# A change to a kernel

A Trainium2 kernel in raw Bass. Each change is traced through the code before it is run; then its result is given, and at the end why.

## The inputs

From the reference program:

~~~python
kernel_name = 'mk_prb_d1_jaxref_r8_3d8673'
~~~

The reference program's inputs, by name, type and shape:

~~~text
L0_attn_x: float32 [2, 1024, 256]
L0_attn_qkv_w: float32 [16, 48]
L0_attn_conv_w0: float32 [8, 1, 3, 3]
L0_attn_conv_b0: float32 [8]
L0_attn_conv_w1: float32 [8, 1, 3, 3]
L0_attn_conv_b1: float32 [8]
L0_attn_proj_w: float32 [16, 16]
L0_attn_proj_b: float32 [16]
L0_attn_ln_w: float32 [16]
L0_attn_ln_b: float32 [16]
L0_ffn_gate_weight: float32 [16, 256]
L0_ffn_e_score_correction_bias: float32 [16]
L0_ffn_gate_proj: float32 [16, 176, 256]
L0_ffn_up_proj: float32 [16, 176, 256]
L0_ffn_down_proj: float32 [16, 256, 176]
L0_ffn_shared_gate_w: float32 [352, 256]
L0_ffn_shared_up_w: float32 [352, 256]
L0_ffn_shared_down_w: float32 [256, 352]
~~~

## The kernel

This version passes the check below. Parts that the changes do not touch are left out, as marked.

~~~python
from contextlib import ExitStack
import concourse.bass as bass
from concourse import mybir
F32 = mybir.dt.float32
F32R = mybir.dt.float32r
I32 = mybir.dt.int32
ALU = mybir.AluOpType
ACT = mybir.ActivationFunctionType
AX = mybir.AxisListType
P = 128
B = 2
ROWS = 1024
H = 256
KT = H // P
T = B * ROWS
C = 16
TOK = H // C
WIN = 8
HD = C // 2
NE = 16
TOP = 6
I = 176
# ... lines 23 to 25 left out
BT = T // NBLK
# ... lines 27 to 33 left out
NT = T * TOP // P + NE - 1
RT = NT + 1
# ... lines 36 to 44 left out
WINDOW_OPS = (41, 41, 41, 41)
AHEAD = 16
SENT_BY = 32
MARKS = (5, 9, 12, 14, 15, 16)
PARTS = 7
READY = {0: MARKS[0] * TOP, MARKS[0] * TOP - NE + 1: MARKS[1] * TOP, MARKS[1] * TOP - NE + 1: TOK * TOP}
DONE = {first: min(mark * TOP + NE - 1, NT) for first, mark in zip((0,) + MARKS[1:], MARKS[1:])}
C_QKV, C_PROJ, C_GATE = 0, 3 * C, 4 * C
C_ROW = C_GATE + KT * NE
R_BIAS, R_LNW, R_LNB, R_PB, R_CW, R_CB = 0, NE, NE + C, NE + 2 * C, NE + 3 * C, NE + 3 * C + 6 * HD
# ... lines 55 to 79 left out
FETCHES = tuple((first, last, k) for first, last in GROUPS for k in range(TOP))
# ... lines 81 to 88 left out
def fetched(n):
    return sum(last - first for first, last, _ in (FETCHES[m] for m in range(n + 1) if place_of(m) == place_of(n)))
# ... lines 91 to 112 left out
def build(nc, x, wall, wexp, consts, out):
    ctx = ExitStack()
    with ctx:
# ... lines 116 to 124 left out
        def sem(name):
            return ctx.enter_context(nc.semaphore(name))
        xn_dram = nc.dram_tensor("xn_dram", [T, H], F32).ap()
        xs_dram = nc.dram_tensor("xs_dram", [NT * P, XW], F32).ap()
        y_dram = nc.dram_tensor("y_dram", [NT * P, H], F32).ap()
# ... lines 130 to 183 left out
        wrec_at = cursor[0]
        wrec = at("wrec", [P, NE * REC])
        after_w, cursor[0] = cursor[0], wrec_at + TAIL * REC * 4
        sil_at = cursor[0]
        sil = at("sil", [P, 2, BT])
        in_lo = at("in_lo", [P, 2, BT], F32R, sil_at)
        tri = at("tri", [P, P], F32R)
        all1 = at("all1", [P, P], F32R)
        selm = at("selm", [P, (TOK + len(MARKS)) * NE], F32R)
        ediag = at("ediag", [P, P], F32R)
        whole = at("whole", [P, (len(MARKS) + 1) * NE], I32)
        assert cursor[0] <= after_w, cursor[0] - after_w
        cursor[0] = after_w
        assert cursor[0] <= 229344, cursor[0]
        guA = [ctx.enter_context(nc.psum_tensor(f"gate{i}", [P, BT], F32)) for i in range(2)]
        guB = [ctx.enter_context(nc.psum_tensor(f"up{i}", [P, BT], F32)) for i in range(2)]
        ps_y = ctx.enter_context(nc.psum_tensor("ps_y", [P, TILES * H], F32))
        misc = [ctx.enter_context(nc.psum_tensor(f"misc{i}", [P, 512], F32)) for i in range(2)]
        x_in = [sem(f"x_in{i}") for i in range(len(XCHUNKS))]
        cst_in, xn_out = sem("cst_in"), sem("xn_out")
        first_zeros, more_zeros = sem("first_zeros"), sem("more_zeros")
        xn_in, out_sp, out_act, w_in, tail_in = sem("xn_in"), sem("out_sp"), sem("out_act"), sem("w_in"), sem("tail_in")
        raw_in = [sem(f"raw_in{i}") for i in range(SHARED)]
        sent = [sem(f"sent{i}") for i in range(LANES)]
        xg_in = [sem(f"xg_in{i}") for i in range(RING)]
        put = [sem(f"put{i}") for i in range(YRING)]
        got = [sem(f"got{i}") for i in range(PLACES)]
        added = sem("added")
        masks, zeros, gen, stat = sem("masks"), sem("zeros"), sem("gen"), sem("stat")
        rstd_ok, shift_ok, xn_ok = sem("rstd_ok"), sem("shift_ok"), sem("xn_ok")
        proj_ok, gw_ok, blk_ok, tp, hi_ok, lo_ok = sem("proj_ok"), sem("gw_ok"), sem("blk_ok"), sem("tp"), sem("hi_ok"), sem("lo_ok")
        logit_ps, sig_in, sig_ok = sem("logit_ps"), sem("sig_in"), sem("sig_ok")
        qkv_ps, qkv_ok, qkv_odd = sem("qkv_ps"), sem("qkv_ok"), sem("qkv_odd")
        tables, tri_ok, sel_ok, prefix_ps, ediag_ok, erow_ps, rows_ok = (
            sem("tables"), sem("tri_ok"), sem("sel_ok"), sem("prefix_ps"), sem("ediag_ok"), sem("erow_ps"), sem("rows_ok"))
        slots_ok, weights_ok, norm_ok = sem("slots_ok"), sem("weights_ok"), sem("norm_ok")
        wsplit_hi, wsplit_lo = sem("wsplit_hi"), sem("wsplit_lo")
# ... lines 221 to 229 stand in the diff
        row = cst[:, C_ROW:CONSTS]
        begins = sc[:, 0:5 * (PARTS + 1) * NE].rearrange("p (n e) -> p n e", n=5)
        seg = sc[:, HD * P - TOK * NE:]
        xw = xrow[:, :].rearrange("p (c w) -> p c w", w=XW)
        attT = qkv[:, 0:4096].rearrange("p (m h r) -> p m h r", h=2, m=16)
        Z = qkv[:, 4096:8192]
        xn2 = qkv[:, 8192:12288]
        SC, VAL, PAIR, GS, GR, BEAT, EIGHT, SUM, ONE, TWO = 0, 256, 512, 896, 960, 1024, 1280, 1408, 1536, 1792
        MORE, SAME, COUNT = 512, 768, 1024
        prodf = prod[:, :, :].rearrange("p a b -> p (a b)")
        def area(a, n):
            return prodf[:, a:a + n]
        def ce(a):
            return area(a, 256).rearrange("p (c e) -> p c e", e=NE)
        def lane_runs():
            return [(slice(32 * a + b, 32 * a + 32, 2), b, slice(a, 64, 4)) for a in range(4) for b in range(B)]
        def by_lane(table, b, r):
            return table[ROWS * b:ROWS * (b + 1), :].rearrange("(c r) w -> r c w", c=C)[r]
        places = [gat[:, i, :] for i in range(FEW - 1)] + [spare[:, :], sc[:, 0:WIDE * H]] + [prod[:, i, H:H + WIDE * H] for i in range(2)]
        def bank(n):
            return (misc[1][:, :], ps_y[:, 0:2 * H], ps_y[:, 2 * H:4 * H])[n % 3]
        def job_bank(n):
            if FIRST_JOBS <= n < EARLY_JOBS:
                return misc[1][:, :]
            if n < FIRST_JOBS:
                return (misc[1][:, :], ps_y[:, 0:2 * H], ps_y[:, 2 * H:4 * H])[n]
            return (misc[1][:, :], misc[0][:, :], ps_y[:, 0:2 * H], ps_y[:, 2 * H:4 * H])[n % 4]
        def qkv_home(bt, i, jh, br):
            c0 = (bt * 2 + br) * COMBO
            home = qkv[:, c0:c0 + COMBO].rearrange("p (t d k) -> p t d k", t=3, d=HD)
# ... lines 260 to 265 stand in the diff
                    engine.wait_ge(lane, 16 * len(range(i, n, LANES)))
        def zero_tiles(engine, t0, t1, done):
            engine.dma_start(xs_dram[t0 * P:t1 * P, :].rearrange("(t p) w -> p t w", p=P),
                             zrow[:, :].unsqueeze(1).to_broadcast([P, t1 - t0, XW])).then_inc(done, 16)
        def zeros_left(engine):
            engine.wait_ge(first_zeros, 16)
            engine.wait_ge(more_zeros, 16 * ((NT - DONE[0]) // ZT))
        def load_x(engine, n, b_of):
            c0, c1 = XCHUNKS[n]
            for run, b, r in lane_runs():
                if b == b_of:
                    engine.dma_start(yacc[run, c0 * H:c1 * H].rearrange("p (c w) -> p c w", w=H),
                                     x[b].rearrange("(c r) w -> r c w", c=C)[r, c0:c1, :]).then_inc(x_in[n], 16)
        def store_out(engine, i, b, done):
            c0, c1 = OUT_CHUNKS[i]
            engine.wait_ge(norm_ok, (c1 - 1) // TILES + 1)
            engine.wait_ge(added, TOP * sum(first < c1 for first, _ in GROUPS))
            for run, b_of, r in lane_runs():
                if b_of == b:
                    engine.dma_start(out[b].rearrange("(c r) w -> r c w", c=C)[r, c0:c1, :],
                                     yacc[run, c0 * H:c1 * H].rearrange("p (c w) -> p c w", w=H)).then_inc(done, 16)
        block = ctx.enter_context(nc.Block())
        @block.sync
        def _(sp):
            for n in range(len(XCHUNKS)):
                load_x(sp, n, 0)
                if n == 0:
                    sp.dma_start(raw[:, 0, :], wall[0]).then_inc(raw_in[0], 16)
                if n == 1:
                    sp.dma_start(cst[:, :], consts).then_inc(cst_in, 16)
            for m in (1, 2):
                sp.dma_start(raw[:, m, :], wall[m]).then_inc(raw_in[m], 16)
            sp.wait_ge(zeros, 1)
            zero_tiles(sp, 0, DONE[0], first_zeros)
            for e in range(TAIL):
                sp.dma_start(wrec[:, e * REC:(e + 1) * REC], wexp[:, e * REC:(e + 1) * REC]).then_inc(w_in, 16)
            for n, t in enumerate(range(DONE[0], NT, ZT)):
                sp.wait_ge(m_ok, ZEROS_AT + n * (UNITS - ZEROS_AT) // ((NT - DONE[0]) // ZT))
                zero_tiles(sp, t, t + ZT, more_zeros)
            sp.wait_ge(d_ok, UNITS)
            sp.wait_ge(erow_ps, 1)
            sp.wait_ge(rows_ok, 2)
            sp.wait_ge(weights_ok, 1)
            sp.wait_ge(m_ok, UNITS)
            sp.dma_start(wrec[:, TAIL * REC:], wexp[:, TAIL * REC:]).then_inc(tail_in, 16)
            sp.wait_ge(qkv_ps, QKV_JOBS - WIN)
            def load_tile(t):
                if t in READY:
                    landed(sp, sent, READY[t])
                if t >= RING:
                    sp.wait_ge(mid_ok, t - RING + 1)
                sp.dma_start(xg[:, t % RING, :], xs_dram[t * P:(t + 1) * P, :]).then_inc(xg_in[t % RING], 16)
            def store_tile(t):
                sp.wait_ge(y_sb, t + 1)
# ... lines 320 to 330 stand in the diff
                if XN_AT <= t < XN_AT + 2 * 4:
                    sp.wait_ge(attx_ok, 16)
                    sp.wait_ge(xn_out, 16 * 8)
                    run, b, r = lane_runs()[t - XN_AT]
                    sp.dma_start(xn2[run, :], xn_dram[ROWS * b:ROWS * (b + 1), :].rearrange("(k m) w -> k (m w)", m=TOK)[r]
                                 ).then_inc(xn_in, 16)
            for i in range(len(OUT_CHUNKS)):
                store_out(sp, i, 0, out_sp)
            sp.wait_ge(out_sp, 16 * 4 * len(OUT_CHUNKS))
            for i in range(YRING):
                sp.wait_ge(put[i], 16 * len(range(i, NT, YRING)))
        @block.gpsimd
        def _(pool):
            nc.gpsimd.memset(ident[:, :], 0.0).then_inc(gen, 1)
            nc.gpsimd.memset(mask8[:, :], 1.0).then_inc(gen, 1)
            nc.gpsimd.memset(expo[:, :], -0.5).then_inc(gen, 1)
            nc.gpsimd.memset(zrow[:, :], 0.0).then_inc(zeros, 1)
            pool.wait_ge(gen, 3)
            nc.gpsimd.affine_select(out=ident[:, :], in_=ident[:, :], compare_op=ALU.not_equal, fill=1.0, base=0,
                                    pattern=[[-1, P]], channel_multiplier=1).then_inc(masks, 1)
            nc.gpsimd.affine_select(out=mask8[:, :], in_=mask8[:, :], compare_op=ALU.is_ge, fill=0.0, base=0,
                                    pattern=[[-C, WIN]], channel_multiplier=1).then_inc(gen, 1)
            pool.wait_ge(gen, 4)
            nc.gpsimd.affine_select(out=mask8[:, :], in_=mask8[:, :], compare_op=ALU.is_ge, fill=0.0, base=C - 1,
                                    pattern=[[C, WIN]], channel_multiplier=-1).then_inc(masks, 1)
            def power(q):
                c0, c1 = XCHUNKS[q]
                pool.wait_ge(stat, q + 1)
                nc.gpsimd.tensor_tensor(rstd[:, c0:c1], mv[:, c0:c1, 1], expo[:, 0:c1 - c0], ALU.pow).then_inc(rstd_ok, 1)
                pool.wait_ge(rstd_ok, q + 1)
                nc.gpsimd.tensor_tensor(mv[:, c0:c1, 0], mv[:, c0:c1, 0], rstd[:, c0:c1], ALU.mult).then_inc(shift_ok, 1)
            def split_lo(m):
                pool.wait_ge(wsplit_hi, m + 1)
                nc.gpsimd.tensor_tensor(w_lo[:, m, :], raw[:, m, :], w_hi[:, m, :].bitcast(F32), ALU.subtract
                                        ).then_inc(wsplit_lo, 1)
            def split_hi(m):
                pool.wait_ge(raw_in[m], 16)
# ... lines 368 to 391 left out
            for n in range(TOK * TOP):
# ... lines 393 to 395 left out
                if n == MARKS[1] * TOP:
                    pool.wait_ge(more_zeros, 16 * ((NT - DONE[0]) // ZT))
# ... lines 398 to 400 left out
                if (n - PACED) * 3 // 5 > 0:
                    pool.wait_ge(mid_ok, (n - PACED) * 3 // 5)
# ... lines 403 to 409 left out
            for n, (first, last, k) in enumerate(FETCHES):
# ... lines 411 to 416 left out
                for c in range(first, last):
# ... lines 418 to 422 left out
        def _(act):
# ... lines 424 to 435 left out
            def qkv_store(n):
# ... lines 437 to 439 left out
                for br in range(2):
                    last = nc.scalar.activation(qkv_home(bt, i, jh, br), src[:, br], ACT.Copy)
                last.then_inc(qkv_ok, 1)
# ... lines 443 to 451 left out
                if u >= 2:
                    act.wait_ge(d_ok, u - 1)
                act.wait_ge(m_ok, u + 1)
                nc.scalar.activation(in_hi[:, u % 2, :], sil[:, u % 2, :], ACT.Copy).then_inc(ihi_ok, 1)
            load_x(act, 0, 1)
            act.wait_ge(zeros, 1)
            nc.scalar.activation(idle[:, :], zrow[:, 0:1], ACT.Copy)
            for n in range(1, len(XCHUNKS)):
                load_x(act, n, 1)
            norm(0)
            norm(1)
            high(0)
            split_hi(0)
            for n in range(2, VISITS):
                norm(n)
                high(n - 1)
            high(VISITS - 1)
            act.wait_ge(sig_in, 1)
            nc.scalar.activation(area(SC, 256), area(SC, 256), ACT.Sigmoid).then_inc(sig_ok, 1)
            for u in range(UNITS):
                first, second, last = late_jobs(u - 2)
                for n in first:
                    qkv_store(n)
                if u >= UNITS - 2:
                    hi(u - 1)
                silu(u)
                if 0 < u < UNITS - 2:
                    hi(u - 1)
                for n in range(FIRST_JOBS) if u == 1 else second + last:
                    qkv_store(n)
            hi(UNITS - 1)
            act.wait_ge(d_ok, UNITS)
            zeros_left(act)
            act.wait_ge(rows_ok, 2)
            for n in range(EARLY_JOBS, QKV_JOBS):
                if not on_vector(n):
                    qkv_store(n)
# ... lines 489 to 510 stand in the diff
                    act.wait_ge(qkv_ps, QKV_JOBS)
                nc.scalar.activation(y_s[:, t % YRING, :], ps_y[:, t % 2 * 2 * H:t % 2 * 2 * H + H], ACT.Copy).then_inc(y_sb, 1)
            def late_step(t):
                for b, piece in ATTX_AT.get(t, ()):
                    bt, br = divmod(b, 2)
                    if (b, piece) == (0, 0):
                        act.wait_ge(xn_out, 16 * 8)
                        landed(act, sent, TOK * TOP)
                    act.wait_ge(att_ok, b + 1)
                    src = qkv[:, b * COMBO:b * COMBO + HD * P]
                    dst = xrow[:, bt * 2048:(bt + 1) * 2048].rearrange("p (i j r d) -> p r d i j", i=WIN, j=16, r=2)[:, br]
                    if br == 0:
                        src = src.rearrange("p (d i j) -> p d i j", d=HD, i=WIN)
                    else:
                        src = src.rearrange("p (d j i) -> p d i j", d=HD, i=WIN)
                    some = slice(2 * piece, 2 * piece + 2)
                    nc.scalar.activation(dst[:, some], src[:, some], ACT.Copy).then_inc(attx_ok, 1)
                for j in TRANSPOSES_AT.get(t, ()):
                    bt, i = divmod(j, WIN)
                    act.wait_ge(at_ps, j + 1)
                    for l in range(2):
                        src = misc[j % 2][:, 0:2 * P].rearrange("p (h c a l) -> p l h c a", h=2, a=4, l=2)[:, l]
                        dst = qkv[:, 0:4096].rearrange("p (v a h l e c b) -> p v e b l h c a", v=4, a=4, h=2, l=2, e=2, b=B
                                                       )[:, i % 4, i // 4, bt, l]
                        last_copy = nc.scalar.activation(dst, src, ACT.Identity, bias=row[:, R_CB:R_CB + 1])
                    last_copy.then_inc(at_sb, 1)
                if t == NORM_AT:
                    act.wait_ge(var_ok, 1)
                    nc.scalar.activation(prod[:, 0, 0:2 * P], mx[:, :, :].rearrange("p h t -> p (h t)"), ACT.Sqrt).then_inc(dev_ok, 1)
                for j in PROJECTIONS_AT.get(t, ()):
                    act.wait_ge(z_ps, j + 1)
                    nc.scalar.activation(xrow[:, j * 512:(j + 1) * 512], misc[j % 2][:, :], ACT.Square).then_inc(sq_ok, 1)
            act.wait_ge(qkv_ps, QKV_JOBS - WIN)
# ... lines 544 to 550 stand in the diff
                    middle(t - 2)
# ... lines 552 to 559 stand in the diff
            for i in range(len(OUT_CHUNKS)):
                store_out(act, i, 1, out_act)
            act.wait_ge(out_act, 16 * 4 * len(OUT_CHUNKS))
        @block.tensor
        def _(pe):
            pe.wait_ge(masks, 1)
            for _ in range(WARM_UP):
                nc.tensor.matmul(guA[0][:, 0:P], ident[:, :], ident[:, :], start=True, stop=True)
            def transposes(n):
                if n >= 3:
                    pe.wait_ge(lo_ok, n - 2)
                pe.wait_ge(xn_ok, 2 * n + 2)
                for i in range(2):
                    for k in range(KT):
                        o = (i * KT + k) * P
                        last = nc.tensor.transpose(bank(n)[:, o:o + P], xw[:, 2 * n + i, k * P:(k + 1) * P], ident[:, :])
                last.then_inc(tp, 1)
            def gate_logits(n):
                pe.wait_ge(lo_ok, n + 1)
                pe.wait_ge(gw_ok, 1)
                for c in (2 * n, 2 * n + 1):
                    for q, (xs, k) in enumerate((xs, k) for xs in (xT_hi, xT_lo) for k in range(KT)):
                        last = nc.tensor.matmul(misc[0][:, c * 2 * NE:(c + 1) * 2 * NE], xs[:, k, c * P:(c + 1) * P], gw[:, k, :],
                                                start=(q == 0), stop=(q == 3))
                last.then_inc(logit_ps, 1)
            def qkv_job(n):
                bt, i, jh = job(n)
                if n == 0:
                    pe.wait_ge(blk_ok, 1)
                    pe.wait_ge(lo_ok, VISITS)
                if n < FIRST_JOBS:
                    before = -1
                elif n < EARLY_JOBS:
                    before = n - 1 if n > FIRST_JOBS else 0
                else:
                    before = n - 4 if n >= EARLY_JOBS + 4 else EARLY_JOBS - 1
                if n == EARLY_JOBS + 1:
                    pe.wait_ge(rows_ok, 2)
# ... lines 598 to 604 left out
                for q, (xs, ws) in enumerate(((xT_hi, blk_hi), (xT_lo, blk_hi), (xT_hi, blk_lo))):
                    last = nc.tensor.matmul(job_bank(n)[:, 0:3 * C * WIN], xs[:, jh, 2 * i + bt:T:16], ws[:, :], start=(q == 0), stop=(q == 2))
                last.then_inc(qkv_ps, 1)
            def prefix():
# ... lines 609 to 617 left out
                for s in range(1, TOK):
                    last = nc.tensor.matmul(misc[0][:, s * NE:wide], all1[:, :], selm[:, 0:wide - s * NE], start=False,
                                            stop=(s == TOK - 1), skip_group_check=True)
                last.then_inc(prefix_ps, 1)
# ... lines 622 to 625 left out
            def gate_up(u, between):
# ... lines 627 to 631 left out
                for a, (ps, done) in enumerate(((guA[u % 2], g_ps), (guB[u % 2], u_ps))):
                    for k in range(KT):
                        w0 = (a * KT + k) * P
                        for q, (ws, xs) in enumerate(((w_hi, xT_hi), (w_hi, xT_lo), (w_lo, xT_hi))):
                            last = nc.tensor.matmul(ps[:, :], ws[:, tile, w0:w0 + P], xs[:, k, b * BT:(b + 1) * BT],
                                                    start=(k == 0 and q == 0), stop=(k == KT - 1 and q == 2))
                    last.then_inc(done, 1)
                    for n in late_jobs(between)[a]:
                        qkv_job(n)
            def down(u):
                tile, b = u % SHARED, u // SHARED
                first, final = tile == 0, tile == SHARED - 1
                if first and b:
                    pe.wait_ge(y_ok, b)
                if u == 0:
                    pe.wait_ge(lo_ok, VISITS)
                    pe.wait_ge(qkv_ok, FIRST_JOBS)
                if u < LO_POOL:
                    pe.wait_ge(ilo_ok, u + 1)
                else:
                    pe.wait_ge(ilo_dve, u + 1 - LO_POOL)
                for t in range(TILES):
                    for q, (xs, ws) in enumerate(((in_hi, w_hi), (in_hi, w_lo), (in_lo, w_hi))):
                        last = nc.tensor.matmul(ps_y[:, t * H:(t + 1) * H], xs[:, u % 2, t * P:(t + 1) * P],
                                                ws[:, tile, UP:WTILE], start=(first and q == 0 and t % 2 == 0),
                                                stop=(final and q == 2), skip_group_check=True)
                last.then_inc(d_ok, 1)
            for n in range(VISITS):
                transposes(n)
                if n >= 2:
                    gate_logits(n - 2)
            gate_logits(VISITS - 2)
            gate_logits(VISITS - 1)
            gate_up(0, -1)
            gate_up(1, -1)
            for n in range(FIRST_JOBS):
                qkv_job(n)
            prefix()
            for s in range(UNITS):
                if s + 2 < UNITS:
                    gate_up(s + 2, s)
                down(s)
                for n in late_jobs(s)[2]:
                    qkv_job(n)
                if s == ROWS_AT:
                    expert_rows()
            def columns(t):
                pe.wait_ge(xg_in[t % RING], 16 * (t // RING + 1))
                if t >= 2:
# ... lines 681 to 687 stand in the diff
                    pe.wait_ge(mid_ok, t - 1)
# ... lines 689 to 712 stand in the diff
                if j >= 2:
                    pe.wait_ge(at_sb, j - 1)
                for h in range(2):
                    a0 = bt * 2048 + i * 256 + h * P
                    last = nc.tensor.transpose(misc[j % 2][:, h * P:(h + 1) * P], xrow[:, a0:a0 + P], ident[:, :])
                last.then_inc(at_ps, 1)
            def project(j):
                if j == 0:
                    pe.wait_ge(proj_ok, 1)
                    pe.wait_ge(at_sb, 16)
                if j >= 2:
                    pe.wait_ge(z_sb, j - 1)
                nc.tensor.matmul(misc[j % 2][:, :], ones[:, :], prow[:, :].unsqueeze(1).to_broadcast([2, 4, P]),
                                 start=True, stop=False, skip_group_check=True)
                for c in range(4):
                    last = nc.tensor.matmul(misc[j % 2][:, c * P:(c + 1) * P], attT[:, 2 * j + c // 2, c % 2], pblk[:, :],
                                            start=False, stop=True, skip_group_check=True)
                last.then_inc(z_ps, 1)
            pe.wait_ge(rows_ok, 2)
            sets = [[pe.alloc_register(f"w_of{s}_{i}") for i in range(4)] for s in range(2)]
            held = {}
# ... lines 734 to 757 stand in the diff
                    project(j)
        @block.vector
        def _(dve):
            mine = Tally()
            def do(ins):
                ins.then_inc(step, 1)
                mine.add()
            def settle(but=0):
                dve.wait_ge(step, mine.value() - but)
            def tt(o, a, b, op, but=0):
                settle(but)
                do(nc.vector.tensor_tensor(o, a, b, op))
            def norms(q):
                c0, c1 = XCHUNKS[q]
                dve.wait_ge(x_in[q], 16 * 8)
                for j in range(c0, c1):
                    do(nc.vector.bn_stats(stats[:, j, :], yacc[:, j * H:(j + 1) * H]))
                settle()
                for j in range(c0, c1):
                    do(nc.vector.bn_aggr(mv[:, j, :], stats[:, j, :]))
                settle()
                do(nc.vector.tensor_scalar(mv[:, c0:c1, 0], mv[:, c0:c1, 0], -1.0, None, ALU.mult))
                nc.vector.tensor_scalar_add(mv[:, c0:c1, 1], mv[:, c0:c1, 1], LN_EPS).then_inc(stat, 1)
            def low(n):
                dve.wait_ge(hi_ok, n + 1)
                wide = slice(2 * n * P, (2 * n + 2) * P)
                nc.vector.tensor_tensor(xT_lo[:, :, wide].rearrange("p k (c l) -> p c k l", c=2),
                                        bank(n).rearrange("p (c k l) -> p c k l", c=2, k=KT),
                                        xT_hi[:, :, wide].bitcast(F32).rearrange("p k (c l) -> p c k l", c=2), ALU.subtract
                                        ).then_inc(lo_ok, 1)
            def gate_weights():
                dve.wait_ge(cst_in, 16)
                gate = cst[:, C_GATE:C_GATE + KT * NE].rearrange("p (k e) -> p k e", k=KT)
                do(nc.vector.tensor_copy(gw[:, :, 0:NE], gate))
                settle()
                nc.vector.tensor_tensor(gw[:, :, NE:2 * NE], gate, gw[:, :, 0:NE].bitcast(F32), ALU.subtract).then_inc(gw_ok, 1)
            def qkv_weights():
# ... lines 795 to 860 left out
            def routing():
# ... lines 862 to 933 left out
                later = slice(2 * NE, (PARTS + 1) * NE)
                tt(work[:, later], shift[:, later], shift[:, NE:PARTS * NE], ALU.subtract)
# ... lines 936 to 939 left out
                do(nc.vector.tensor_scalar(work[:, later], work[:, later], float(P), None, ALU.mult))
# ... lines 941 to 1006 left out
            def y_sum(b):
                dve.wait_ge(d_ok, SHARED * (b + 1))
                for j in range(TILES):
                    c = TILES * b + j
                    acc = yacc[:, c * H:(c + 1) * H]
                    last = nc.vector.scalar_tensor_tensor(acc, ps_y[:, j * H:(j + 1) * H], row[:, R_LNB + c:R_LNB + c + 1], acc,
                                                          ALU.add, ALU.add)
                    if j + 1 < TILES:
                        do(last)
                last.then_inc(y_ok, 1)
# ... lines 1017 to 1024 left out
            def qkv_store(n):
# ... lines 1026 to 1028 left out
                for br in range(2):
                    last = nc.vector.tensor_copy(qkv_home(bt, i, jh, br), src[:, br])
                last.then_inc(qkv_odd, 1)
            def keys(ap, d):
                return ap.rearrange("p (d w k) -> p d k w", d=HD, k=WIN)[:, d]
            def attention():
                kwq = "p (k w q) -> p k w q"
                for b in range(2 * B):
# ... lines 1037 to 1071 left out
                    taps = row[:, R_CW:R_CW + 6 * HD].rearrange("p (r t d) -> p r t d", r=2, t=3)[:, br]
                    v3, q3, p3 = (a.rearrange("p (d w t) -> p d w t", d=HD, t=WIN) for a in (vv, q, prod[:, 0, :]))
                    v2, q2, p2 = (a.rearrange("p d w t -> p d (w t)") for a in (v3, q3, p3))
                    tt(q2, v2, taps[:, 1].unsqueeze(2).to_broadcast([P, HD, P]), ALU.mult)
                    yield
                    for t, (o, i) in ((0, (slice(1, 8), slice(0, 7))), (2, (slice(0, 7), slice(1, 8)))):
                        tt(p2, v2, taps[:, t].unsqueeze(2).to_broadcast([P, HD, P]), ALU.mult)
                        yield
                        tt(q3[:, :, :, o], q3[:, :, :, o], p3[:, :, :, i], ALU.add)
                        yield
                    dve.wait_ge(exp_ok, b + 1)
                    settle()
                    do(nc.vector.tensor_reduce(rs, st, AX.X, ALU.add))
                    yield
                    settle()
                    do(nc.vector.reciprocal(rs, rs))
                    yield
                    tt(sk, sk, rs.unsqueeze(1).to_broadcast([P, WIN, P]), ALU.mult)
                    yield
                    def value(n, but):
                        pk = sk[:, n].rearrange("p (w q) -> p w q", q=WIN)
                        vk = vv.rearrange("p (d w k) -> p k d w", d=HD, k=WIN)[:, n]
                        tt(prod[:, n % 2, :].rearrange("p (d w q) -> p d w q", d=HD, q=WIN),
                           pk.unsqueeze(1).to_broadcast([P, HD, 16, WIN]), vk.unsqueeze(3).to_broadcast([P, HD, 16, WIN]),
                           ALU.mult, but)
                    for n in range(0, WIN, 2):
                        value(n, 1 if n else 0)
                        yield
                        value(n + 1, 1)
                        yield
                        tt(q, q, prod[:, 0, :], ALU.add, 1)
                        yield
                        settle()
                        if n + 2 < WIN:
                            do(nc.vector.tensor_tensor(q, q, prod[:, 1, :], ALU.add))
                        else:
                            nc.vector.tensor_tensor(q, q, prod[:, 1, :], ALU.add).then_inc(att_ok, 1)
                        yield
# ... lines 1110 to 1132 stand in the diff
            Zt = Z.rearrange("p (t c) -> p t c", c=C)
            var = mx[:, :, :].rearrange("p h t -> p (h t)")
            dev, newton = prod[:, 0, 0:2 * P], prod[:, 1, 0:2 * P]
            def projected(j):
                dve.wait_ge(sq_ok, j + 1)
                nc.vector.tensor_tensor(Zt[:, 32 * j:32 * j + 32, :], misc[j % 2][:, :].rearrange("p (t c) -> p t c", c=C),
                                        row[:, R_LNW:R_LNW + C].unsqueeze(1).to_broadcast([P, 32, C]), ALU.mult).then_inc(z_sb, 1)
                do(nc.vector.tensor_reduce(var[:, 32 * j:32 * j + 32],
                                           xrow[:, j * 512:(j + 1) * 512].rearrange("p (t c) -> p t c", c=C), AX.X, ALU.add))
            def normalise():
                settle()
                nc.vector.tensor_scalar(var, var, 1.0 / C, LN_EPS, ALU.mult, ALU.add).then_inc(var_ok, 1)
                yield
                dve.wait_ge(dev_ok, 1)
                do(nc.vector.reciprocal(dev, dev))
                yield
                tt(newton, dev, dev, ALU.mult)
                tt(newton, newton, var, ALU.mult)
                yield
                settle()
                do(nc.vector.tensor_scalar(newton, newton, -0.5, 1.5, ALU.mult, ALU.add))
                tt(dev, dev, newton, ALU.mult)
                yield
                dve.wait_ge(z_sb, 8)
                dve.wait_ge(xn_in, 16 * 8)
                xt = xn2.rearrange("p (t c) -> p t c", c=C)
                for b in range(NBLK):
                    some = slice(TILES * b, TILES * b + TILES)
                    part = Zt[:, :, some]
                    acc = yacc[:, b * 1024:(b + 1) * 1024].rearrange("p (c t) -> p c t", c=TILES)
                    tt(part, part, dev.unsqueeze(2).to_broadcast([P, 2 * P, TILES]), ALU.mult)
                    yield
                    tt(part, part, xt[:, :, some], ALU.add)
                    yield
                    settle()
                    dve.wait_ge(added, sums.value())
                    nc.vector.tensor_tensor(acc, acc, part.rearrange("p t c -> p c t"), ALU.add).then_inc(norm_ok, 1)
# ... lines 1170 to 1172 left out
            def add_results(n):
                first, last, _ = FETCHES[n]
                acc = yacc[:, first * H:last * H]
# ... lines 1176 to 1178 left out
                if parts.value():
                    dve.wait_ge(norm_ok, parts.value())
                nc.vector.tensor_tensor(acc, acc, places[place_of(n)][:, 0:(last - first) * H], ALU.add).then_inc(added, 1)
                sums.add()
            route = routing()
            heads = attention()
            for u in range(-1, UNITS):
                if u >= 0:
                    mult(u)
                for _ in range(ROUTE_PLAN.get(u, 0)):
                    next(route, None)
                if u >= LO_POOL:
                    lo(u)
                if u % SHARED == 0 and u > 0:
                    y_sum(u // SHARED - 1)
                if u == ROWS_AT + 2:
                    assert next(route, None) is None
                    tile_experts()
                for _ in range(HEADS_PLAN.get(u, 0)):
                    next(heads)
            y_sum(NBLK - 1)
            zeros_left(dve)
            for i in range(EARLY_JOBS // 4):
                qkv_store(EARLY_JOBS + 4 * i + 3)
                next(heads)
            assert AHEAD == sum(HEADS_PLAN.values()) + EARLY_JOBS // 4
            dve.wait_ge(qkv_ps, QKV_JOBS)
            projection_weights()
            late = normalise()
            sets = [[dve.alloc_register(f"weight_of{s}_{i}") for i in range(4)] for s in range(2)]
            dve.wait_ge(rows_ok, 2)
            for t in range(NT):
                if t % 4 == 0:
                    group = sets[t // 4 % 2]
                    nc.vector.load(group, e_row[0:1, t:t + 4])
                    held = [nc.vector.snap(r, min_val=H, max_val=H + NE - 1) for r in group]
                if t - 1 in EXP_AT and t >= 2:
# ... lines 1216 to 1223 stand in the diff
                for j in PROJECTIONS_AT.get(t - 1, ()):
                    projected(j)
                for n in ADD_AT.get(t, ()):
                    add_results(n)
                if t >= NORM_AT:
                    next(late)
            assert next(heads, None) is None
            for i, _ in enumerate(late):
                if i % 2:
                    add_results(sums.value())
            for n in range(sums.value(), len(FETCHES)):
                add_results(n)
EXP_AT = {next(t for t in range(1, NT) if quota_until(t - 1) >= sum(WINDOW_OPS[:b]) + 17 - AHEAD): b for b in range(2 * B)}
def kernel(**inputs):
    import numpy as np
    import concourse.bacc as bacc
    from concourse.bass_utils import run_bass_kernel_spmd as run
    a = {k: np.asarray(v) for k, v in inputs.items()}
    def tiles_up(w):
        w = np.concatenate([w, np.zeros((-len(w) % P, H), w.dtype)])
        return w.reshape(-1, P, KT, P).transpose(0, 3, 2, 1)
    def tiles_down(w):
        w = np.concatenate([w, np.zeros((-len(w) % P, H), w.dtype)])
        return w.reshape(-1, P, H)
    g = tiles_up(a["L0_ffn_shared_gate_w"])
    u = tiles_up(a["L0_ffn_shared_up_w"])
    d = tiles_down(a["L0_ffn_shared_down_w"].T)
    wall = np.ascontiguousarray(np.concatenate([g.reshape(SHARED, P, KT * P), u.reshape(SHARED, P, KT * P), d], axis=2))
    both = np.concatenate([a["L0_ffn_gate_proj"], a["L0_ffn_up_proj"]], axis=1)
    both = both.reshape(NE, 2 * I, KT, P).transpose(3, 0, 2, 1).reshape(P, NE, KT * 2 * I)
    low = a["L0_ffn_down_proj"].reshape(NE, H, 2, HALF).transpose(3, 0, 2, 1).reshape(HALF, NE, 2 * H)
    low = np.concatenate([low, np.zeros((P - HALF, NE, 2 * H), low.dtype)])
    wexp = np.ascontiguousarray(np.concatenate([both, low], axis=2).reshape(P, NE * REC))
    taps = np.stack([a["L0_attn_conv_w0"][:, 0, 1, :].T, a["L0_attn_conv_w1"][:, 0, :, 1].T])
    vec = np.concatenate([a["L0_ffn_e_score_correction_bias"], a["L0_attn_ln_w"], a["L0_attn_ln_b"], a["L0_attn_proj_b"],
                          taps.reshape(-1)])
    bias = np.tile(np.concatenate([a["L0_attn_conv_b0"], a["L0_attn_conv_b1"]]), WIN)[:, None]
# ... lines 1261 to 1271 left out
~~~

## The check

Each version is built for the chip and then run in the instruction-level simulator with its race detector on. The run must end, and the outputs must be finite and agree with the reference within bounds. A version can fail by a data race, a semaphore race, a deadlock, NaN or inf, wrong values, a read of memory that it has not written, or a refusal by the build. The simulator fills memory that was never written with NaN and refuses most reads of bytes that still belong to an earlier tile. The race detector takes semaphore waits and drains, with what follows from them, as order. Queue order serves between TensorE's matmuls and transposes, except in the row-tile case below; on another engine it does not order a compute instruction's write after an earlier compute instruction's read, whatever the distance. It also counts as data races, when nothing orders them, two engines on one PSUM bank and 32-partition quadrant, reads included; two matmuls from different row tiles of one tiling mode into one bank and quadrant; and two Pool instructions in which different Q7 cores both read or both write the same 16 partitions, the cores being counted from each operand's start partition. A wait on an engine's compute instruction covers its earlier compute instructions. Most reads of SBUF or PSUM bytes last written under another tensor's name are refused, padding included.

## Change 1, to the kernel above

~~~diff
--- before.py
+++ after.py
@@ -221,9 +221,8 @@
         g_ps, u_ps, sil_ok, m_ok, ihi_ok, ilo_ok, ilo_dve = (
             sem("g_ps"), sem("u_ps"), sem("sil_ok"), sem("m_ok"), sem("ihi_ok"), sem("ilo_ok"), sem("ilo_dve"))
         d_ok, y_ok = sem("d_ok"), sem("y_ok")
-        xt_ps, xt_sb, gu_ps, gate_ok, mid_ok, it_ps, it_sb, yt_ps, y_sb = (
-            sem("xt_ps"), sem("xt_sb"), sem("gu_ps"), sem("gate_ok"), sem("mid_ok"), sem("it_ps"), sem("it_sb"),
-            sem("yt_ps"), sem("y_sb"))
+        round_ps, xt_sb, gate_ok, mid_ok, it_sb, y_sb = (
+            sem("round_ps"), sem("xt_sb"), sem("gate_ok"), sem("mid_ok"), sem("it_sb"), sem("y_sb"))
         step, sub_ok, exp_ok, att_ok, attx_ok = sem("step"), sem("sub_ok"), sem("exp_ok"), sem("att_ok"), sem("attx_ok")
         at_ps, at_sb, z_ps, z_sb, sq_ok = sem("at_ps"), sem("at_sb"), sem("z_ps"), sem("z_sb"), sem("sq_ok")
         var_ok, dev_ok = sem("var_ok"), sem("dev_ok")
@@ -260,6 +259,8 @@
             if br == 0:
                 return home[:, :, :, i * 16 + jh * 8:i * 16 + jh * 8 + 8]
             return home.rearrange("p t d (j i) -> p i t d j", i=WIN)[:, i, :, :, jh * 8:jh * 8 + 8]
+        def rounds(t, later):
+            return t + later + 3
         def landed(engine, lanes, n):
             for i, lane in enumerate(lanes):
                 if len(range(i, n, LANES)):
@@ -320,11 +321,11 @@
                 sp.dma_start(y_dram[t * P:(t + 1) * P, :], y_s[:, t % YRING, :]).then_inc(put[t % YRING], 16)
             for t in range(LEAD):
                 load_tile(t)
-            for t in range(NT + 3):
+            for t in range(NT + 4):
                 if t + LEAD < NT:
                     load_tile(t + LEAD)
-                if t >= 3:
-                    store_tile(t - 3)
+                if t >= 4:
+                    store_tile(t - 4)
                 if t - XN_OUT_AT in range(2 * 4):
                     run, b, r = lane_runs()[t - XN_OUT_AT]
                     sp.dma_start(by_lane(xn_dram, b, r), xw[run, :, 0:H]).then_inc(xn_out, 16)
@@ -489,22 +490,22 @@
             def columns(t):
                 if t - 3 in EXP_AT:
                     act.wait_ge(xt_sb, t)
-                act.wait_ge(xt_ps, t + 1)
+                act.wait_ge(round_ps, rounds(t, -2))
                 nc.scalar.activation(xgT[:, t % 2, :], guB[t % 2][:, 0:H], ACT.Copy).then_inc(xt_sb, 1)
             def gate(t):
-                act.wait_ge(gu_ps, t + 1)
+                act.wait_ge(round_ps, rounds(t, 0))
                 if t >= 2:
                     act.wait_ge(mid_ok, t - 1)
                 nc.scalar.activation(gate_s[:, t % 2, :], guA[t % 2][:, 0:I], ACT.Silu).then_inc(gate_ok, 1)
             def middle(t):
                 if t in EXP_AT:
                     act.wait_ge(it_sb, t)
-                act.wait_ge(it_ps, t + 1)
+                act.wait_ge(round_ps, rounds(t, 2))
                 nc.scalar.activation(interT[:, t % 2, :], ps_y[0:HALF, t % 2 * 2 * H + H:(t % 2 + 1) * 2 * H], ACT.Copy).then_inc(it_sb, 1)
             def result(t):
-                if t + 2 in EXP_AT and t:
+                if t + 3 in EXP_AT and t:
                     act.wait_ge(y_sb, t)
-                act.wait_ge(yt_ps, t + 1)
+                act.wait_ge(round_ps, rounds(t, 4))
                 if t >= YRING:
                     act.wait_ge(put[t % YRING], 16 * (t // YRING))
                 elif t == 0:
@@ -544,7 +545,7 @@
             act.wait_ge(d_ok, UNITS)
             columns(0)
             columns(1)
-            for t in range(NT + 3):
+            for t in range(NT + 4):
                 if t < NT:
                     gate(t)
                 if 2 <= t < NT + 2 and t - 1 not in EXP_AT:
@@ -552,8 +553,8 @@
                 if t in EXP_AT:
                     exponentials(EXP_AT[t])
                 else:
-                    if t >= 3:
-                        result(t - 3)
+                    if t >= 4:
+                        result(t - 4)
                     if t + 2 < NT:
                         columns(t + 2)
                 late_step(t)
@@ -681,7 +682,7 @@
                     pe.wait_ge(xt_sb, t - 1)
                 for k in range(KT):
                     last = nc.tensor.transpose(guB[t % 2][:, k * P:(k + 1) * P], xg[:, t % RING, k * P:(k + 1) * P], ident[:, :])
-                last.then_inc(xt_ps, 1)
+                return last
             def gate_up_tile(t, record):
                 pe.wait_ge(xt_sb, t + 1)
                 if t >= 2:
@@ -689,24 +690,26 @@
                 for k in range(KT):
                     last = nc.tensor.matmul(guA[t % 2][:, 0:2 * I], xgT[:, t % 2, k * P:(k + 1) * P],
                                             wrec[:, bass.ds(record + k * 2 * I, 2 * I)], start=(k == 0), stop=(k == KT - 1))
-                last.then_inc(gu_ps, 1)
+                return last
             def middle(t):
                 pe.wait_ge(mid_ok, t + 1)
                 if t >= 2:
-                    pe.wait_ge(y_sb, t - 1)
+                    pe.wait_ge(it_sb, t - 1)
                 elif t == 0:
                     pe.wait_ge(qkv_ok, QKV_JOBS - EARLY_JOBS // 4)
                     pe.wait_ge(qkv_odd, EARLY_JOBS // 4)
                 for k in range(2):
                     o = t % 2 * 2 * H + H + k * P
                     last = nc.tensor.transpose(ps_y[0:HALF, o:o + P], inter_s[:, t % 2, k * HALF:(k + 1) * HALF], ident[:, :])
-                last.then_inc(it_ps, 1)
+                return last
             def down_tile(t, record):
                 pe.wait_ge(it_sb, t + 1)
+                if t >= 2:
+                    pe.wait_ge(y_sb, t - 1)
                 for k in range(2):
                     last = nc.tensor.matmul(ps_y[:, t % 2 * 2 * H:t % 2 * 2 * H + H], interT[:, t % 2, k * P:(k + 1) * P],
                                             wrec[0:HALF, bass.ds(record + KT * 2 * I + k * H, H)], start=(k == 0), stop=(k == 1))
-                last.then_inc(yt_ps, 1)
+                return last
             def transpose_attention(j):
                 bt, i = divmod(j, WIN)
                 pe.wait_ge(attx_ok, 8 * bt + 8)
@@ -734,24 +737,26 @@
             pe.wait_ge(m_ok, UNITS)
             for n in range(EARLY_JOBS, QKV_JOBS):
                 qkv_job(n)
-            columns(0)
-            columns(1)
+            columns(0).then_inc(round_ps, 1)
+            columns(1).then_inc(round_ps, 1)
             pe.wait_ge(w_in, 16 * TAIL)
             pe.wait_ge(tail_in, 16)
-            for t in range(NT + 3):
+            for t in range(NT + 4):
                 if t < NT:
                     if t % 4 == 0:
                         group = sets[t // 4 % 2]
                         nc.tensor.load(group, w_row[0:1, t:t + 4])
                         for i in range(4):
                             held[t + i] = nc.tensor.snap(group[i], min_val=0, max_val=(NE - 1) * REC)
-                    gate_up_tile(t, held[t])
+                if t + 2 < NT:
+                    last = columns(t + 2)
+                if t >= 4:
+                    last = down_tile(t - 4, held[t - 4])
                 if 2 <= t <= NT + 1:
-                    middle(t - 2)
-                if t >= 3:
-                    down_tile(t - 3, held[t - 3])
-                if t + 2 < NT:
-                    columns(t + 2)
+                    last = middle(t - 2)
+                if t < NT:
+                    last = gate_up_tile(t, held[t])
+                last.then_inc(round_ps, 1)
                 for j in TRANSPOSES_AT.get(t, ()):
                     transpose_attention(j)
                 for j in PROJECTIONS_AT.get(t, ()):
@@ -1110,23 +1115,21 @@
                     dve.wait_ge(att_ok, b + 1)
             def middle(t, weight):
                 dve.wait_ge(gate_ok, t + 1)
-                if t >= 2:
-                    dve.wait_ge(it_ps, t - 1)
                 nc.vector.scalar_tensor_tensor(inter_s[:, t % 2, :], guA[t % 2][:, I:2 * I], xg[:, t % RING, bass.ds(weight, 1)],
                                                gate_s[:, t % 2, :], ALU.mult, ALU.mult).then_inc(mid_ok, 1)
             def tile_columns(t):
                 dve.wait_ge(xt_sb, t)
-                dve.wait_ge(xt_ps, t + 1)
+                dve.wait_ge(round_ps, rounds(t, -2))
                 nc.vector.tensor_copy(xgT[:, t % 2, :], guB[t % 2][:, 0:H]).then_inc(xt_sb, 1)
             def tile_middle(t):
                 if t:
                     dve.wait_ge(it_sb, t)
-                dve.wait_ge(it_ps, t + 1)
+                dve.wait_ge(round_ps, rounds(t, 2))
                 nc.vector.tensor_copy(interT[:, t % 2, :], ps_y[0:HALF, t % 2 * 2 * H + H:(t % 2 + 1) * 2 * H]).then_inc(it_sb, 1)
             def tile_result(t):
                 if t:
                     dve.wait_ge(y_sb, t)
-                dve.wait_ge(yt_ps, t + 1)
+                dve.wait_ge(round_ps, rounds(t, 4))
                 if t >= YRING:
                     dve.wait_ge(put[t % YRING], 16 * (t // YRING))
                 nc.vector.tensor_copy(y_s[:, t % YRING, :], ps_y[:, t % 2 * 2 * H:t % 2 * 2 * H + H]).then_inc(y_sb, 1)
@@ -1216,8 +1219,8 @@
                     tile_middle(t - 2)
                 middle(t, held[t % 4])
                 if t in EXP_AT:
-                    if t >= 3:
-                        tile_result(t - 3)
+                    if t >= 4:
+                        tile_result(t - 4)
                     tile_columns(t + 2)
                 for _ in range(attention_quota(t)):
                     next(heads)
~~~

### Trace

1. The hunks in order.
- Semaphores: `xt_ps`, `gu_ps`, `it_ps`, `yt_ps` are replaced by one `round_ps`.
- New helper `rounds(t, later) = t + later + 3`.
- SP loop: NT+4 trips, `store_tile(t - 4)`; touches `y_s`, `y_dram`, `put`, `y_sb`.
- ACT `columns`, `gate`, `middle`, `result`: wait on `round_ps` at t+1, t+3, t+5, t+7; the handover test becomes `t + 3 in EXP_AT`.
- ACT loop: NT+4 trips, `result(t - 4)`.
- PE `columns`, `gate_up_tile`, `middle`, `down_tile` return `last` with no increment. `middle` waits `it_sb >= t - 1` in place of `y_sb >= t - 1`; `down_tile` gains `y_sb >= t - 1`. Banks: `guA`, `guB`, `ps_y`.
- PE loop: order columns(t+2), down_tile(t-4), middle(t-2), gate_up_tile(t), one increment a round.
- DVE `middle` loses `dve.wait_ge(it_ps, t - 1)` (buffer `inter_s`); the three tile helpers wait on `round_ps`.
- DVE loop: `tile_result(t - 4)`.

2. Sizes. T = 2048, NT = 2048·6/128 + 15 = 111. `ps_y` is read up to column 4H = 1024 fp32, which is two banks. Tile t uses columns `t % 2 * 512` to +512, one whole bank: result in the first 256 columns, the transposed middle in the last 256. The Trainium skill, "PSUM — Partial Sum Buffer", states that two engines on one bank and quadrant collide even at disjoint columns, so the bank is the unit to guard.

3. Counting `round_ps`. The two prologue columns give 1 and 2; round r gives r+3. The Trainium skill, "TensorE: Matmul & The Clock Gate", states that matmuls finish in program order, so the increment on the last one covers the round.
- columns(t), t ≥ 2, is in round t-2, value t+1; columns(0), columns(1) need 1, 2. Matches `rounds(t, -2)`.
- gate_up_tile(t) in round t: t+3. middle(t) in round t+2: t+5. down_tile(t) in round t+4: t+7. All match.
- Last trips: round 111 has down(107), middle(109); round 112 down(108), middle(110); rounds 113 and 114 down(109), down(110). Each has a `last`. Final value 117 = `rounds(110, 4)`. Only PE increments, in order, so each threshold is met by one increment.

4. Can the coarser rounds deadlock? PE round r needs: `xt_sb >= r+1` (ACT columns(r), trip r-2); `it_sb >= r-3` (copy of middle(r-4), trip r-2); `y_sb >= r-5` (result(r-6), trip r-2); `mid_ok >= r-1` (DVE middle(r-2), after gate(r-2), trip r-2). ACT trip t needs `round_ps >= t+3` in gate(t), middle(t-2) (t-2+5), result(t-4) (t-4+7) and columns(t+2) (t+2+1): round t each time. So round r hangs only on trip r-2, and trip t only on round t. On DVE, `tile_middle(t - 2)`, `tile_result(t - 4)` and `tile_columns(t + 2)` also need round t. The waits in `load_tile` use RING and LEAD, which are left out. No cycle among the printed waits.

5. `ps_y` bank r%2, PE round r against readers. Round r writes down(r-4) and middle(r-2) there. Earlier readers: the copy of middle(r-4), closed by `pe.wait_ge(it_sb, t + 1)` in down_tile; result(r-6), closed by the new `pe.wait_ge(y_sb, t - 1)`, which precedes middle(r-2) in the round as well. For r = 2, 3 the bank has no earlier tile reader; for r = 4, 5 `it_sb >= 1, 2` covers middle(0), middle(1). Later readers wait for round r. Round r+1 uses the other bank, round r+2 waits for both copies of trip r. The PE side is ordered.

6. Does middle(r-2) spoil down(r-4) in the same bank? They use disjoint columns, and the down group, `start=(k == 0)` to `stop=(k == 1)`, is complete before the transposes; clearing written-bits leaves data. The values stand.

7. `inter_s` after the removed wait. DVE middle(t) writes slot t%2, last read by PE middle(t-2) in round t. DVE waits `gate_ok >= t+1`; ACT gate(t) waited `round_ps >= t+3`, the end of round t. The chain replaces the removed wait.

8. `interT`, `guA`, `guB`, `xgT`. The copy of middle(t) overwrites the slot read by down(t-2) in round t+2 and waits for t+5, that round. gate_up_tile keeps `mid_ok >= t - 1`; PE columns keeps `xt_sb >= t - 1`. The copy into `xgT` for tile t+2 waits t+3, after gate_up_tile(t) read that slot. Four hazards, each with its wait.

9. Registers. The load at t%4 == 0 overwrites the set loaded at t-8, used by down(t-8) to down(t-5), rounds t-4 to t-1. All are issued before the load; down(t-4) uses the other set.

10. ACT against DVE on `ps_y`, the exponential trips. Let e be in EXP_AT. Which engine copies what?
- Trip e: ACT runs gate(e), then `middle(t - 2)` since `t - 1 not in EXP_AT`, so middle(e-2), then exponentials. DVE runs `tile_result(e - 4)` and `tile_columns(e + 2)`.
- Trip e+1: DVE runs `tile_middle(e - 1)` under `t - 1 in EXP_AT`; ACT skips middle and runs `result(e - 3)`.
With the lag of 3, the pairs were middle(e-2) with result(e-3), and middle(e-1) with result(e-2): opposite parities, different banks. With the lag of 4 they are middle(e-2) with result(e-4), and middle(e-1) with result(e-3): same parity, same bank. Partitions `0:HALF` of the middle read overlap quadrant 0 of the 128-partition result read.

11. Is ACT middle(e-2) ordered with DVE `tile_result(e - 4)`? ACT waits `round_ps >= e+3` and at most on `it_sb`. DVE waits `gate_ok >= e+1` (gate(e), which stands before ACT middle(e-2)), `y_sb >= e-4` (result(e-5), ACT trip e-1), `round_ps >= e+3` and `put`. None of these counts ACT middle(e-2), whose `it_sb` increment DVE first waits for in `tile_middle(e - 1)`, a trip later. ACT does not wait for `y_sb >= e-3` until result(e-3). Two engines read bank e%2, quadrant 0, unordered, whenever e ≥ 4.

12. The second pair. ACT `result(e - 3)` waits `y_sb >= e-3`, which is DVE `tile_result(e - 4)`, before `tile_middle(e - 1)` in DVE's stream. `tile_middle(e - 1)` waits `it_sb >= e-1` and `round_ps >= e+4`, neither counting result(e-3). Both are released by round e+1 and read bank (e+1)%2 together. This needs e ≥ 3.

13. Do such e exist? The thresholds are 41b + 17 - 16 = 1, 42, 83, 124 attention steps. `quota_until` is left out, so the exact trips cannot be formed; the guards `t >= 4` and `t >= 2` allow for an early first one, and the four keys are spread by 41 steps each, so the later ones lie past trip 4 unless a few trips carry over 80 steps.

14. Handover of `y_sb`. `t + 3 in EXP_AT` selects result(e-3), the ACT copy after DVE's result(e-4); `tile_result` waits `y_sb >= t`. The increments stay in tile order, and `store_tile(t)` still waits `y_sb >= t + 1`.

15. Weighing. Counts, deadlock, `inter_s` and the PE side of `ps_y` close. The open finding is steps 11 and 12: ACT and DVE read one `ps_y` bank and quadrant with no wait between them, on every schedule, and the check counts reads by two engines there as a data race. The run is expected to stop with a data race at the first exponential trip with e ≥ 3, before any value is compared.

Verdict before the run: it fails with a data race (chance of passing: 6 in 100).

### Result

The version failed with a data race.

~~~text
PsumBankConflict: PSUM bank conflict (core 0): DVE READ(ps_y) and the earlier Activation READ(ps_y) both use PSUM bank 5, partitions 0-31, and nothing orders them: the earlier instruction is Activation instruction #216 and engine DVE is only synchronized with Activation instructions through #215.
Prior Instruction I-1978 : ACT Activation wait:S[round_ps]>=28 out=[dt.float32@interT_86_set+256:[[512, 88], [1, 256]]] in=[dt.float32@ps_y_set+768:[[1024, 88], [1, 256]], 0, 1, 0] func=ActivationFunctionType.Copy  update:S[it_sb]++1
Current Instruction I-8950 : DVE TensorCopy wait:S[put1]>=80 out=[dt.float32@y_s_78_set+256:[[1024, 128], [1, 256]]] in=[dt.float32@ps_y_set+512:[[1024, 128], [1, 256]]]  update:S[y_sb]++1
~~~

## Trying a fix

Steps 10 to 12 found it. `round_ps>=28` is ACT `middle(23)`; `put1>=80` fits DVE `tile_result(21)`, so e = 25, both on bank 5. A repair must order that pair and step 12's: the helpers need waits on `it_sb` and `y_sb`.

~~~diff
--- before.py
+++ after.py
@@ -1125,4 +1125,6 @@
                 if t:
                     dve.wait_ge(it_sb, t)
+                if t >= 2:
+                    dve.wait_ge(y_sb, t - 1)
                 dve.wait_ge(round_ps, rounds(t, 2))
                 nc.vector.tensor_copy(interT[:, t % 2, :], ps_y[0:HALF, t % 2 * 2 * H + H:(t % 2 + 1) * 2 * H]).then_inc(it_sb, 1)
@@ -1130,4 +1132,5 @@
                 if t:
                     dve.wait_ge(y_sb, t)
+                dve.wait_ge(it_sb, t + 3)
                 dve.wait_ge(round_ps, rounds(t, 4))
                 if t >= YRING:
~~~

`it_sb >= t + 3` counts ACT middle(e-2), which needs only round e; `y_sb >= t - 1` counts ACT result(e-3), which needs round e+1, DVE's earlier result and an older store. DVE already awaits those rounds, and its next `middle` awaits gate(e+1), so no cycle appears. The remaining risk is a fault hidden behind the first, such as a left-out plan that counted on the lag of 3. A pass is likely. Chance of passing: 88 in 100.

The patched version passed the check.

The run confirms that the check passes with both waits; the patched version was not run on a chip. The patch cures the fault: each pair of ScalarE and VectorE reads of one `ps_y` bank is now ordered, and the lag of 4 and `round_ps` stay. It gives up the overlap of those two pairs, one in an exponential trip and one in the trip after it. Neither wait was run alone, so that the `y_sb` wait is needed rests on step 12's reading of the code and not on a run. The reading of `put1>=80` as tile 21 takes `YRING` to be 4, and the argument that no cycle appears leans on `RING` and `LEAD`, through the loads that `sp` issues before that older store; all three values are left out above. The pass settles that the patched run does not deadlock.

## Why change 1 failed

The rule that decides the case comes from the message and the Trainium skill, "PSUM — Partial Sum Buffer": two engines on one bank and quadrant must be ordered, reads included, even at disjoint columns. Before the change, the lag of 3 gave the two copies tiles of opposite parity, hence different banks.

A chip would be harmed where the two reads overlap in time: that page states that ScalarE and VectorE reads of one bank and quadrant raise `PSUM_COLLISION` when they overlap, and that colliding readers mostly get wrong data.

The trace in hindsight. Steps 10 and 11 decided it. Step 12's second pair is ordered in the patched version by DVE's wait on `y_sb`; no run showed that pair by itself.

Step 4, "hangs only on trip r-2, and trip t only on round t", is false: PE also waits on `xg_in`, `attx_ok`, `at_sb`, `z_sb`; ACT on `put`, `att_ok`, `at_ps`, `z_ps`. Step 13, "over 80 steps", is false for the second key: 42 steps reach it; 83 and 124 reach the others.

Steps 4 and 13 rested on left-out lines (`RING`, `LEAD`, `quota_until`). The message settles that a key past trip 4 exists; the patched version ends in the simulator with the same round waits.

To carry over. When a pipeline lag changes in a loop that alternates PSUM banks by tile parity, recompute which copies of one trip share a bank and a 32-partition quadrant. Where ScalarE and VectorE split such copies, look for a wait, or a chain of waits, that orders one reader after the other, since a shared wait on TensorE does not.
